# A change to a kernel

A Trainium2 kernel in raw Bass. Each change is traced through the code before it is run; then its result is given, and at the end why.

## The inputs

From the reference program:

~~~python
kernel_name = 'mk_cond_seq_d4_seqx_r4_2608f1'
~~~

The reference program's inputs, by name, type and shape:

~~~text
x: float32 [32, 64, 256]
cond_1024: float32 [32, 256]
mask_BxS_bf0: bool [32, 64]
L0_cond_w_adaln1: float32 [512, 256]
L0_cond_b_adaln1: float32 [512]
L0_cond_w_adaln2: float32 [512, 256]
L0_cond_b_adaln2: float32 [512]
L0_cond_wq: float32 [256, 256]
L0_cond_bq: float32 [256]
L0_cond_wk: float32 [256, 256]
L0_cond_bk: float32 [256]
L0_cond_wv: float32 [256, 256]
L0_cond_bv: float32 [256]
L0_cond_wo: float32 [256, 256]
L0_cond_bo: float32 [256]
L0_cond_w1: float32 [1024, 256]
L0_cond_b1: float32 [1024]
L0_cond_w2: float32 [256, 1024]
L0_cond_b2: float32 [256]
L1_cond_norm1_w: float32 [256]
L1_cond_norm1_b: float32 [256]
L1_cond_norm2_w: float32 [256]
L1_cond_norm2_b: float32 [256]
L1_cond_adaln1_W: float32 [256, 768]
L1_cond_adaln1_b: float32 [768]
L1_cond_adaln2_W: float32 [256, 768]
L1_cond_adaln2_b: float32 [768]
L1_cond_in_proj_W: float32 [256, 1024]
L1_cond_conv_w: float32 [512, 1, 4]
L1_cond_conv_b: float32 [512]
L1_cond_x_proj_W: float32 [512, 80]
L1_cond_dt_proj_W: float32 [16, 512]
L1_cond_dt_proj_b: float32 [512]
L1_cond_A_log: float32 [512, 32]
L1_cond_Dp: float32 [512]
L1_cond_out_proj_W: float32 [512, 256]
L1_cond_w1: float32 [256, 384]
L1_cond_w2: float32 [256, 384]
L1_cond_w3: float32 [384, 256]
L2_cond_Wqkv: float32 [256, 768]
L2_cond_Wproj: float32 [256, 256]
L2_cond_bproj: float32 [256]
L2_cond_W1: float32 [256, 1024]
L2_cond_b1: float32 [1024]
L2_cond_W2: float32 [1024, 256]
L2_cond_b2: float32 [256]
L2_cond_g1: float32 [256]
L2_cond_be1: float32 [256]
L2_cond_g2: float32 [256]
L2_cond_be2: float32 [256]
L2_cond_Wada: float32 [256, 1536]
L2_cond_bada: float32 [1536]
L3_cond_adaln_mamba_w: float32 [256, 768]
L3_cond_adaln_mamba_b: float32 [768]
L3_cond_adaln_mlp_w: float32 [256, 768]
L3_cond_adaln_mlp_b: float32 [768]
L3_cond_mlp_w1: float32 [256, 512]
L3_cond_mlp_w2: float32 [256, 512]
L3_cond_mlp_w3: float32 [512, 256]
L3_cond_fwd_in_w: float32 [256, 1024]
L3_cond_fwd_xproj_w: float32 [512, 640]
L3_cond_fwd_dt_bias: float32 [512]
L3_cond_fwd_A_log: float32 [512, 64]
L3_cond_fwd_D: float32 [512]
L3_cond_fwd_out_w: float32 [512, 256]
L3_cond_bwd_in_w: float32 [256, 1024]
L3_cond_bwd_xproj_w: float32 [512, 640]
L3_cond_bwd_dt_bias: float32 [512]
L3_cond_bwd_A_log: float32 [512, 64]
L3_cond_bwd_D: float32 [512]
L3_cond_bwd_out_w: float32 [512, 256]
~~~

## The kernel

This version passes the check below. Parts that the changes do not touch are left out, as marked.

~~~python
import itertools
from contextlib import ExitStack
import numpy as np
import concourse.bass as bass
from concourse import mybir
P = 128
D = 256
KC = D // P
BATCH, SEQ = 32, 64
TOKENS = BATCH * SEQ
T = 512
NBLK = TOKENS // T
BB = T // SEQ
# ... lines 14 to 18 left out
DI = 512
DC = DI // P
# ... lines 21 to 38 left out
VCONV = _at
NVEC = _at + 16
# ... lines 41 to 54 left out
SCALE, SHIFT, GATE = range(3)
# ... lines 56 to 62 left out
HIDDEN1 = 3
# ... lines 64 to 73 left out
def pipe_jobs3(r):
    run, head = 0 <= r < RUNS, r < RUNS - 1
    jobs = []
# ... lines 77 to 97 left out
    if head:
        jobs += [(f"dt{j}", DC, 3) for j in range(DC)] + [("bc", DC, 3 if closes(r) else 9)]
    if closes(r):
        jobs += [("down0", DC, 5)]
    if head:
        jobs += [("bt", 1, 3)] + [(f"dtx{t}", 1, 3) for t in range(TT)]
    return jobs
def pipe_jobs1(r):
    head, tail = r < RUNS - 1, r >= 2 and r % 2 == 0
    first, gated = r % 2 == 1 and head, r >= 3 and r % 2 == 1 or r == RUNS
    norms = tail or r % 2 == 1 and r > 0
    jobs = []
# ... lines 110 to 128 stand in the diff
    if gated:
        jobs += [("down0", HIDDEN1, 3), ("down1", HIDDEN1, 8)]
    elif head and r % 2:
        jobs[-1] = ("dt3", 1, 12)
    if 0 <= r and r % 2 == 0 and head:
        jobs += [(f"z{j}", KC, 3) for j in range(DC)]
    if head:
        jobs += [("bt", 1, 3)] + [(f"dtx{t}", 1, 3) for t in range(TT)]
    return jobs
class Plan:
    def __init__(self, jobs, stride, start, end):
# ... lines 140 to 147 left out
    def read(self, name, later):
        return self.piece(name, self.at[name][1] - 1) + later
class Pipe:
    def __init__(self, states, together, jobs, stride, starts):
        self.states, self.together, self.jobs = states, together, jobs
# ... lines 153 to 160 left out
PIPES = {1: Pipe(32, 2, pipe_jobs1, 1, lambda r: 2 if r % 2 else 12 if r >= 2 else 28),
         3: Pipe(64, 1, pipe_jobs3, 2, lambda r: 2 if r >= 3 and r % 2 else 13 if r >= 1 else 3)}
SKIPS = (17, 19, 21, 23)
def pipe_steps1():
    pe, act, dve, pool = [], [], [], []
    for r in range(-1, RUNS + 1):
        head, tail = r < RUNS - 1, r >= 2 and r % 2 == 0
        first, gated = r % 2 == 1 and head, r >= 3 and r % 2 == 1 or r == RUNS
# ... lines 169 to 173 left out
        if tail:
            a += ["yt"]
            v += ["yt"] + [f"ytb{j}" for j in range(DC)] + ["out0", "x0", "out1", "x1"]
        if head and r % 2 == 0:
            a += ["silu_x"]
        if norms:
            a += ["square"]
            v += ["mean", "normed"]
            g += ["scaled", "h"]
        if head and r % 2 == 0:
            a += ["bc"]
# ... lines 185 to 199 stand in the diff
            g += ["product0", "product1"]
        if gated:
            v += ["down0", "end0", "down1", "end1"]
        if 0 <= r and r % 2 == 0 and head:
            a += ["silu_z"]
# ... lines 205 to 208 left out
        for to, names in ((act, a), (dve, v), (pool, g)):
            to += [f"{n}@{r}" for n in names]
# ... lines 211 to 214 left out
        run, head = 0 <= r < RUNS, r < RUNS - 1
# ... lines 216 to 251 left out
        for to, names in ((act, a), (dve, v), (pool, g)):
# ... lines 253 to 334 left out
def build(nc, a, out, c_rows):
# ... lines 336 to 339 left out
    with ctx:
# ... lines 341 to 345 left out
        MOD = sb("modulation", [P, len(SITES), 3, KC, BATCH])
        VEC = sb("vectors", [P, NVEC])
# ... lines 348 to 356 left out
        SCR = sb("scratch", [P, 2048])
# ... lines 358 to 360 left out
        WC = sb("weights_c", [P, 15360])
        WORK = sb("work", [P, 21504])
        PS = ctx.enter_context(nc.psum_tensor("psum", [P, 8, T], f32))
        def region(base, at, *dims):
            n = int(np.prod(dims))
            v = base[:, at:at + n]
            if len(dims) == 1:
                return v
            names = "abcd"[:len(dims)]
            return v.rearrange(f"p ({' '.join(names)}) -> p {' '.join(names)}",
                               **{k: s for k, s in zip(names[1:], dims[1:])})
# ... lines 372 to 381 left out
        XC_A = region(WORK, 18432, KC, T)
        SQ_A = region(WORK, 19456, KC, T)
        RSTD_A = region(WORK, 20480, T)
        LN_A = (XC_A, SQ_A, RSTD_A)
        NEXT_A = (region(WORK, 9216, KC, T), region(WORK, 10240, KC, T), region(WORK, 20992, T))
# ... lines 387 to 392 stand in the diff
        SG1 = lambda r: region(WORK, 19456, HIDDEN1, T) if r < RUNS else region(WC, 6720, HIDDEN1, T)
        GLU1 = lambda r: region(WORK, 9216, HIDDEN1, T) if r < RUNS else region(WC, 13824, HIDDEN1, T)
        XDBL = region(WC, 6208, T)
        A1 = region(WC, 15168, DC, 32)
        AHEAD = {
# ... lines 398 to 439 left out
        W1 = dict(inp=region(WC, 0, KC, 2 * DI), bc=region(WC, 2048, DC, 80), dt=region(WC, 2368, DI),
                  out=region(WC, 2880, DC, D))
        WM1 = dict(w1=region(WC, 3904, KC, 384), w2=region(WC, 4672, KC, 384), w3=region(WC, 5440, HIDDEN1, D))
# ... lines 443 to 453 left out
        def vec(name, c):
            return ZERO[:, 0:1] if name is None else VEC[:, VCOL[name] + c:VCOL[name] + c + 1]
# ... lines 456 to 489 left out
        def _(sp):
# ... lines 491 to 637 left out
        def _(pe):
            def pipeline(l):
                pl, st, ss, buf = PIPES[l], pipe[l], scan_sems[l], AHEAD[l]
                mine = st["pe"]
                pe.wait_ge(dma_w[l], 16 * NW[l])
                def made(engine, name):
                    pe.wait_ge(st[engine].semaphore, st[engine].lead(name))
# ... lines 645 to 649 left out
                def first(wait):
                    return lambda k: wait() if k == 0 else None
# ... lines 652 to 658 left out
                    def product(name, readers, weights, moving, ready=None, rows=P):
                        bank = next(banks)
                        for k in range(len(moving)):
                            yield plan.piece(name, k)
                            if k == 0:
                                claim(bank, *readers)
                            if ready:
                                ready(k)
                            last = nc.tensor.matmul(PS[0:rows, bank, :], weights[k], moving[k],
                                                    start=(k == 0), stop=(k == len(moving) - 1))
                        last.then_inc(mine.sem(f"{name}@{r}"), 1)
# ... lines 670 to 679 left out
                def chunk(w, j):
                    return [w[:, k, j * P:(j + 1) * P] for k in range(w.shape[1])]
                def tail(r, product, turn, by, yt, w, loaded=None):
# ... lines 683 to 685 left out
                    def gated(k):
# ... lines 687 to 695 left out
                def mean(r, product, by, nb, ready=None):
# ... lines 697 to 706 left out
                def beside1(r):
                    product, turn, by = jobs_of(r)
                    head, ends = r < RUNS - 1, r >= 2 and r % 2 == 0
                    norm1, gated = r % 2 == 1 and head, r >= 3 and r % 2 == 1 or r == RUNS
                    norms = ends or r % 2 == 1 and r > 0
                    nb = (r + 1) // 2 % NBLK if r % 2 else r // 2 - 1
                    xs = [XS1[:, k, :] for k in range(DC)]
                    h = [H[:, k, :] for k in range(KC)]
                    h2 = [H1B[:, k, :] for k in range(KC)]
# ... lines 716 to 721 stand in the diff
                        yield from mean(r, product, by, nb, first(lambda: made("dve", f"x1@{r}")) if ends else None)
# ... lines 723 to 739 stand in the diff
                    if gated and not norm1:
# ... lines 741 to 748 stand in the diff
                    if head:
                        for j in range(DC):
                            yield from product(f"dt{j}", [by("dve", f"dt{j}")], [W1["dt"][0:32, j * P:(j + 1) * P]],
                                               [XDBL[0:32, :]], first(lambda: made("act", f"bc@{r}")))
                    if gated:
                        for c in range(KC):
                            yield from product(f"down{c}", [by("dve", f"end{c}")], chunk(WM1["w3"], c),
                                               [GLU1(r)[:, k, :] for k in range(HIDDEN1)],
                                               lambda k: made("dve", f"up{k}@{r}"))
                    if 0 <= r and r % 2 == 0 and head:
                        for j in range(DC):
                            yield from product(f"z{j}", [by("dve", f"z{j}")], chunk(W1["inp"], DC + j), h)
# ... lines 761 to 764 left out
                def beside3(r):
# ... lines 766 to 787 left out
                    def gates(*chunks):
                        for j in chunks:
                            yield from product(f"z{j}", [by("dve", f"z{j}")], chunk(W3["z"], j), h,
                                               first(lambda: pe.wait_ge(dma_wz, 16 * r)) if r > 0 else None)
# ... lines 792 to 943 left out
            def attention(l, following, preceding=None):
                st = steps[l]
                mine = st["pe"]
                def made(engine, name):
                    pe.wait_ge(st[engine].semaphore, st[engine].lead(name))
# ... lines 949 to 970 left out
                for i in range(-1 if l == 0 else 0, NBLK + 1):
                    now, mlp, nxt = 0 <= i < NBLK, i >= 1, i < NBLK
                    def by(engine, name):
                        return st[engine].semaphore, st[engine].lead(f"{name}@{i}")
                    def ahead(second, last):
                        name = second if l == 0 else last
                        while i == NBLK and name and pipe[l + 1]["pe"].next < pipe[l + 1]["pe"].place[f"{name}@-1"]:
                            next(following)
# ... lines 979 to 981 left out
                    def product(name, bank, reads, weights, moving, ready=None):
                        claim(bank, reads)
                        for k in range(len(moving)):
                            if ready:
                                ready(k)
                            last = nc.tensor.matmul(PS[:, bank, :], weights[k], moving[k],
                                                    start=(k == 0), stop=(k == len(moving) - 1))
                        last.then_inc(mine.sem(f"{name}@{i}"), 1)
# ... lines 990 to 1168 left out
        def _(act):
# ... lines 1170 to 1175 left out
            f(CSILU[:, :, :], COND[:, :, :], ACT.Silu).then_inc(cond_silu_ready, 1)
            act.wait_ge(const_ready, 1)
            def pipeline(l):
                pl, st, ss, buf = PIPES[l], pipe[l], scan_sems[l], AHEAD[l]
                mine = st["act"]
                def made(engine, name):
                    act.wait_ge(st[engine].semaphore, st[engine].lead(name))
# ... lines 1183 to 1186 left out
                def copy_sums(r, yt, done):
                    yield 9
                    made("pe", f"dtx3@{r - 2}")
                    act.wait_ge(ss["sum_done"], r * pl.states)
# ... lines 1191 to 1197 left out
                def deviation(r, plan, rstd, done):
                    yield plan.read("var", 2)
                    made("pe", f"var@{r}")
                    f(rstd, rstd, ACT.Ln, bias=EPSC[:, 0:1]).then_inc(done("var"), 1)
                    made("act", f"var@{r}")
                    f(rstd, rstd, ACT.Exp, scale=-0.5).then_inc(done("rstd"), 1)
                def gate(r, tensor, at, last, name, done, copied="act"):
                    yield at
                    made(copied, f"{last}@{r}")
                    tables(SILU)
                    f(tensor, tensor, ACT.Silu).then_inc(done(name), 1)
                    tables(EXP_LN)
# ... lines 1210 to 1216 left out
                def scaled_inputs(r, plan, bank, done):
                    for t in (0, 1):
                        yield plan.read(f"dtx{t}", 2)
                        made("pe", f"dtx{t}@{r}")
                        f(buf["dtx"][(r + 1) % 2][:, t, :], bank[f"dtx{t}"], ACT.Copy).then_inc(done(f"dtx{t}"), 1)
                def beside1(r):
                    plan, bank, done = jobs_of(r)
                    head, ends = r < RUNS - 1, r >= 2 and r % 2 == 0
                    norm1, gated = r % 2 == 1 and head, r >= 3 and r % 2 == 1 or r == RUNS
# ... lines 1226 to 1240 stand in the diff
                        if r >= 0:
                            act.wait_ge(crow_out[1], 16 * (r + 1))
# ... lines 1243 to 1250 stand in the diff
                        yield from silu_x(25, XC1, added)
                    if norms:
                        yield from square(r, plan, done)
                    if head and r % 2 == 0:
# ... lines 1255 to 1271 stand in the diff
                    if 0 <= r and r % 2 == 0 and head:
                        yield from gate(r, Z1, plan.read("z3", 5), "z3", "silu_z", done, "dve")
                    if head:
                        yield plan.read("bt", 2)
                        made("pe", f"bt@{r}")
# ... lines 1277 to 1280 left out
                        f(buf["b"][(r + 1) % 2], bank["bt"][:, 0:TT * 80].rearrange(
                            "p (t n) -> p t n", t=TT)[:, :, 16:48], ACT.Copy).then_inc(done("bt"), 1)
                        yield from scaled_inputs(r, plan, bank, done)
                def beside3(r):
                    plan, bank, done = jobs_of(r)
                    run, head = 0 <= r < RUNS, r < RUNS - 1
                    def copy(name, dst):
                        yield plan.read(name, 2)
                        made("pe", f"{name}@{r}")
                        f(dst, bank[name], ACT.Copy).then_inc(done(name), 1)
# ... lines 1291 to 1302 left out
                    if closes(r):
                        made("act", f"gate3@{r}")
                        f(SG3, SG3, ACT.Silu).then_inc(done("silu_g"), 1)
                    if head:
                        made("dve", f"in3@{r}")
                        f(XS3, XS3, ACT.Silu).then_inc(done("silu_x"), 1)
                    if run:
                        made("dve", f"z3@{r}")
                        f(Z3, Z3, ACT.Silu).then_inc(done("silu_z"), 1)
                    tables(EXP_LN)
                    if head:
# ... lines 1314 to 1318 left out
                        f(BCROW, bank["bc"], ACT.Copy).then_inc(done("bc"), 1)
# ... lines 1320 to 1323 left out
                        f(buf["b"][(r + 1) % 2], bank["bt"][:, 0:TT * 64].rearrange("p (t n) -> p t n", t=TT),
                          ACT.Copy).then_inc(done("bt"), 1)
                        yield from scaled_inputs(r, plan, bank, done)
                beside = beside1 if l == 1 else beside3
                def finish():
                    def done(name):
                        return mine.sem(name)
                    def bank_pair(first):
                        return PS[:, first:first + 2, :].rearrange("p b (j n) -> p (b j) n", n=T // 2)
                    act.wait_ge(ss["sum_done"], RUNS * pl.states)
                    for i in range(2):
                        f(YT3[:, 2 * i, :], PS[:, 2 * i, :], ACT.Copy).then_inc(done(f"yt_{i}"), 1)
# ... lines 1336 to 1338 left out
                    for i in range(2):
                        made("pe", f"var_{i}")
                        f(RSTD_L[:, HALF[i]], PS[:, 4 + i, 0:T // 2], ACT.Ln, bias=EPSC[:, 0:1]).then_inc(done(f"var_{i}"), 1)
                        made("act", f"var_{i}")
                        f(RSTD_L[:, HALF[i]], RSTD_L[:, HALF[i]], ACT.Exp, scale=-0.5).then_inc(done(f"rstd_{i}"), 1)
                    tables(SILU)
                    for i in range(2):
                        made("pe", f"gate_{i}")
                        f(SG_L[:, :, HALF[i]], bank_pair((6, 0)[i]), ACT.Silu).then_inc(done(f"silu_g_{i}"), 1)
                def decay_of(q):
# ... lines 1349 to 1353 left out
                    if q >= DECAYS:
                        act.wait_ge(ss["state_ready"], q - DECAYS + 1)
# ... lines 1356 to 1358 left out
                    f(seqs[:, :, lo:lo + SEQ - 1], dts[:, :, lo:lo + SEQ - 1], ACT.Exp,
                      scale=rate).then_inc(ss["decay_ready"], 1)
                def scale_input(s, t):
                    r, n = divmod(s, pl.states)
                    if t == 0 and s >= INPUTS:
                        act.wait_ge(ss["input_ready"], (s - INPUTS + 1) * DC)
# ... lines 1365 to 1369 left out
                    weight = buf["b"][r % 2][:, t, n:n + 1]
# ... lines 1371 to 1374 left out
                    if t < scaled:
                        last = f(buf["scaled"][s % INPUTS][t], buf["dtx"][r % 2][:, t, :], ACT.Copy, scale=weight)
                        if t == scaled - 1 and loaded:
                            last.then_inc(ss["scaled_ready"], 1)
                    elif not loaded:
                        f(buf["diagonal"][:, s // 2 % 2, s % 2, :], IDENT[:, :], ACT.Copy,
                          scale=weight).then_inc(ss["scaled_ready"], 1)
# ... lines 1382 to 1402 left out
            def attention(l, following, preceding=None):
# ... lines 1404 to 1406 left out
                for i in range(-1 if l == 0 else 0, NBLK + 1):
                    now, mlp, nxt = 0 <= i < NBLK, i >= 1, i < NBLK
                    def made(engine, name):
                        act.wait_ge(st[engine].semaphore, st[engine].lead(f"{name}@{i}"))
                    def done(name):
                        return mine.sem(f"{name}@{i}")
                    def ahead(second, last):
                        name = second if l == 0 else last
                        while i == NBLK and name and pipe[l + 1]["act"].next < pipe[l + 1]["act"].place[f"{name}@-1"]:
                            next(following)
# ... lines 1417 to 1419 left out
                    def project(name, dst, bank):
                        for c in range(KC):
                            made("pe", f"{name}{c}")
                            f(dst[:, c, :], PS[:, bank + c, :], ACT.Identity,
                              bias=vec(cfg["b" + name], c)).then_inc(done(f"{name}{c}"), 1)
                    def square(name, centred, to):
                        made("dve", f"{name}_centred")
                        f(to, centred, ACT.Square).then_inc(done(f"{name}_square"), 1)
                    def rsqrt(name, bank, rstd):
                        made("pe", f"{name}_var")
                        f(rstd, PS[:, bank, :], ACT.Ln, bias=EPSC[:, 0:1]).then_inc(done(f"{name}_var"), 1)
                        made("act", f"{name}_var")
                        f(rstd, rstd, ACT.Exp, scale=-0.5).then_inc(done(f"{name}_rstd"), 1)
# ... lines 1433 to 1442 left out
                    def turned(p):
                        made("pe", f"tr{p}")
                        f(PT[:, p % 2, :, :], PS[:, 2:4, :].rearrange("p a (h n) -> p (a h) n", n=P),
                          ACT.Copy).then_inc(done(f"pt{p}"), 1)
                    def outputs(p):
                        made("pe", f"av{p}")
                        for c in range(KC):
                            last = f(AO[:, c, p * P:(p + 1) * P], PS[:, 4, c * P:(c + 1) * P],
                                     ACT.Identity, bias=vec(cfg["bv"], c))
                        last.then_inc(done(f"o{p}"), 1)
                    def gelus(*chunks):
                        tables(GELU)
                        for j in chunks:
                            made("pe", f"up{j}")
                            f(G[l][:, j, :], PS[:, (6, 7, 5)[j % 3], :], ACT.Gelu,
                              bias=vec(cfg["b1"], j)).then_inc(done(f"gelu{j}"), 1)
                        tables(EXP_LN)
                    behind("yt")
                    if now:
                        project("k", KF, 0)
                    behind("square")
                    if mlp:
                        square("ln2", LN_A[0], LN_A[1])
                    ahead(None, "silu_x")
                    if now:
                        project("q", Q, 2)
                    if nxt:
                        square("next", NEXT_A[0], NEXT_A[1])
                    behind("rstd")
                    if mlp:
                        rsqrt("ln2", 7, LN_A[2])
                    if now:
# ... lines 1475 to 1518 left out
        def _(dve):
# ... lines 1520 to 1524 left out
            def pipeline(l):
                pl, st, ss, buf = PIPES[l], pipe[l], scan_sems[l], AHEAD[l]
                mine = st["dve"]
                def made(engine, name):
                    dve.wait_ge(st[engine].semaphore, st[engine].lead(name))
# ... lines 1530 to 1533 left out
                def by_sequence(ap):
                    return ap.rearrange("p (b s) -> p b s", s=SEQ)
                def zero_first(q):
                    col = SEQ - 1 if q // pl.steps % 2 else 0
                    v.memset(by_sequence(buf["decay"][q % DECAYS])[:, :, col:col + 1], 0.0).then_inc(ss["zeroed"], 1)
                def gated(r, plan, bank, done, name, total, c, b, site):
                    yield plan.read(name, 3)
                    made("pe", f"{name}@{r}")
                    gate = MOD[:, site, GATE, c, b * BB:(b + 1) * BB].unsqueeze(2).broadcast_to([P, BB, SEQ])
                    product, x = by_sequence(bank[name]), X[:, c, b * T:(b + 1) * T]
                    v.tensor_tensor(product, product, gate, ALU.mult).then_inc(done(name), 1)
# ... lines 1545 to 1547 left out
                def tail(r, plan, bank, done, yt, z, z_made, b, between=()):
                    yield 9
                    made("pe", f"dtx3@{r - 2}")
                    dve.wait_ge(ss["sum_done"], r * pl.states)
# ... lines 1552 to 1555 left out
                    for j in range(DC):
# ... lines 1557 to 1559 left out
                        v.tensor_tensor(YG[:, j, :], bank[f"ytb{j}"], z[:, j, :], ALU.mult).then_inc(done(f"ytb{j}"), 1)
                    for c in range(KC):
                        yield from gated(r, plan, bank, done, f"out{c}", f"x{c}", c, b, 2 * l)
                def centre(r, plan, bank, done, nb):
                    yield plan.read("mean", 3)
                    made("pe", f"mean@{r}")
                    v.tensor_tensor(XC, X[:, :, nb * T:(nb + 1) * T],
                                    bank["mean"].unsqueeze(1).broadcast_to([P, KC, T]),
                                    ALU.subtract).then_inc(done("mean"), 1)
                def normed(r, plan, bank, done):
# ... lines 1570 to 1572 left out
                    v.tensor_tensor(XC, XC, bank["var"].unsqueeze(1).broadcast_to([P, KC, T]),
                                    ALU.mult).then_inc(done("normed"), 1)
                def rectify(r, plan, bank, done, bias):
                    for j in range(DC):
                        yield plan.read(f"dt{j}", 3)
                        made("pe", f"dt{j}@{r}")
                        v.tensor_scalar(buf["dt"][(r + 1) % 2][:, j, :], bank[f"dt{j}"], vec(bias, j), None,
                                        ALU.add).then_inc(done(f"dt{j}"), 1)
                def scaled_inputs(r, plan, bank, done):
                    for t in (2, 3):
# ... lines 1583 to 1612 stand in the diff
                    norm1, mlp = r % 2 == 1 and head, r >= 3 and r % 2 == 1 or r == RUNS
                    norms = ends or r % 2 == 1 and r > 0
                    nb = (r + 1) // 2 % NBLK if r % 2 else r // 2 - 1
                    if ends:
                        yield from tail(r, plan, bank, done, YT1(r), Z1, f"silu_z@{r - 2}", nb)
                    if norms:
# ... lines 1619 to 1626 stand in the diff
                            made("pe", f"up{j}@{r}")
                            made("act", f"silu_g@{r}")
                            v.tensor_tensor(GLU1(r)[:, j, :], SG1(r)[:, j, :], bank[f"up{j}"],
                                            ALU.mult).then_inc(done(f"up{j}"), 1)
                    if head:
                        yield from rectify(r, plan, bank, done, "L1_cond_dt_proj_b")
                    if mlp:
                        for c in range(KC):
                            yield from gated(r, plan, bank, done, f"down{c}", f"end{c}", c, r // 2 - 1, 3)
# ... lines 1636 to 1644 left out
                def beside3(r):
# ... lines 1646 to 1659 left out
                    def gates(*chunks):
                        for j in chunks:
                            yield from copy(f"z{j}", Z3[:, j, :], f"ytb{j}@{r}" if r >= 1 else None)
# ... lines 1663 to 1679 left out
                    if closes(r):
                        for j in range(DC):
# ... lines 1682 to 1684 left out
                            v.tensor_tensor(GLU3[:, j, :], SG3[:, j, :], bank[f"up{j}"],
                                            ALU.mult).then_inc(done(f"up{j}"), 1)
# ... lines 1687 to 1693 left out
                def finish():
                    b = NBLK - 1
                    def done(name):
                        return mine.sem(name)
# ... lines 1698 to 1701 left out
                    def residual(name, total, i, bank, site):
                        made("pe", f"{name}_{i}")
                        seqs = slice(b * BB + i * BB // 2, b * BB + (i + 1) * BB // 2)
                        gate = MOD[:, site, GATE, :, seqs].unsqueeze(3).broadcast_to([P, KC, BB // 2, SEQ])
                        product = PS[:, bank, :].rearrange("p (c b s) -> p c b s", c=KC, s=SEQ)
                        v.tensor_tensor(product, product, gate, ALU.mult).then_inc(done(f"{name}_{i}"), 1)
                        made("dve", f"{name}_{i}")
                        x = X[:, :, b * T + i * T // 2:b * T + (i + 1) * T // 2]
                        v.tensor_tensor(x, x, halved(PS[:, bank, :]), ALU.add).then_inc(done(f"{total}_{i}"), 1)
                    dve.wait_ge(ss["sum_done"], RUNS * pl.states)
# ... lines 1712 to 1714 left out
                    for i in range(2):
                        made("pe", f"ytb_{i}")
                        v.tensor_tensor(YG[:, :, HALF[i]], bank_pair(4 + 2 * i), Z3[:, :, HALF[i]],
                                        ALU.mult).then_inc(done(f"ytb_{i}"), 1)
# ... lines 1719 to 1725 left out
                    for i in range(2):
                        made("act", f"rstd_{i}")
                        made("pool", f"scaled_{i}")
                        v.tensor_tensor(XC_L[:, :, HALF[i]], XC_L[:, :, HALF[i]],
                                        RSTD_L[:, HALF[i]].unsqueeze(1).broadcast_to([P, KC, T // 2]),
                                        ALU.mult).then_inc(done(f"normed_{i}"), 1)
                    for i in range(2):
                        made("pe", f"up_{i}")
                        made("act", f"silu_g_{i}")
                        v.tensor_tensor(GLU_L[:, :, HALF[i]], SG_L[:, :, HALF[i]], bank_pair(2 + 2 * i),
                                        ALU.mult).then_inc(done(f"up_{i}"), 1)
# ... lines 1737 to 1742 left out
                for q in range(pl.scans):
# ... lines 1744 to 1756 left out
                    if q > 0 and soon < pl.scans and soon % pl.steps < DECAYS:
                        dve.wait_ge(ss["state_ready"], q)
# ... lines 1759 to 1770 left out
            def attention(l, following, preceding=None):
# ... lines 1772 to 1807 left out
                for i in range(-1 if l == 0 else 0, NBLK + 1):
                    now, mlp, nxt = 0 <= i < NBLK, i >= 1, i < NBLK
                    upcoming = 2 * l if i + 1 < NBLK else 2 * l + 2
                    def made(engine, name, at=i):
                        dve.wait_ge(st[engine].semaphore, st[engine].lead(f"{name}@{at}"))
                    def done(name):
                        return mine.sem(f"{name}@{i}")
                    def ahead(second, last):
                        name = second if l == 0 else last
                        while i == NBLK and name and pipe[l + 1]["dve"].next < pipe[l + 1]["dve"].place[f"{name}@-1"]:
                            next(following)
# ... lines 1819 to 1821 left out
                    def residual(total, source, at, c, bank, bias, gate):
# ... lines 1823 to 1828 left out
                        by_sequence = MOD[:, gate, GATE, c, (i - 1) * BB:i * BB].unsqueeze(2).broadcast_to([P, BB, SEQ])
                        v.scalar_tensor_tensor(out=seqs(PS[:, bank, :]), in0=seqs(PS[:, bank, :]), scalar=bias,
                                               in1=by_sequence, op0=ALU.add,
                                               op1=ALU.mult).then_inc(done(f"{total}{c}_gated"), 1)
# ... lines 1833 to 1838 left out
                    def add_chunks(name, of, to):
                        v.tensor_tensor(to[:, 0, :], of[:, 0], of[:, 1], ALU.add).then_inc(done(name), 1)
                    def normed(name, h, rstd):
                        made("act", f"{name}_rstd")
                        made("dve", f"{name}_scaled")
                        v.tensor_tensor(h, h, rstd.unsqueeze(1).broadcast_to([P, KC, T]),
                                        ALU.mult).then_inc(done(f"{name}_normed"), 1)
# ... lines 1846 to 1849 left out
                    def seen(p):
# ... lines 1851 to 1853 left out
                        v.scalar_tensor_tensor(
                            out=s, in0=PS[:, 0:2, :].rearrange("p c (h m) -> p (c h) m", m=SEQ),
                            scalar=float(HD) ** -0.5, in1=add.unsqueeze(1).broadcast_to([P, HEADS, SEQ]),
                            op0=ALU.mult, op1=ALU.add).then_inc(done(f"seen{p}"), 1)
# ... lines 1858 to 1870 left out
                        if l == 0 and i == 0:
                            site_made(s, (7, 6, 5)[s % 3])
                    behind("mean")
                    if mlp:
                        for c, bank in enumerate((7, 3)):
# ... lines 1876 to 1882 stand in the diff
                        n = (i + 1) % NBLK
                        add_chunks("next_added", X[:, :, n * T:(n + 1) * T], NEXT_A[1])
                    if mlp:
                        centre("ln2", LN_A[0], 5, i - 1)
                        ahead("conv1_3", "in3")
                    if nxt:
                        centre("next", NEXT_A[0], 4, (i + 1) % NBLK)
                    behind("normed")
                    if mlp:
                        if l == 0 and i == NBLK:
                            site_made(6, 4)
                        made("act", "ln2_square")
                        add_chunks("ln2_squares", LN_A[1], LN_A[1])
                        v.tensor_tensor(both(H2), both(LN_A[0]), wide(2 * l + 1, SCALE, i - 1),
                                        ALU.mult).then_inc(done("ln2_scaled"), 1)
# ... lines 1898 to 1919 left out
                    if nxt:
                        v.tensor_tensor(both(NEXT_A[0]), both(NEXT_A[0]), wide(upcoming, SCALE, (i + 1) % NBLK),
                                        ALU.mult).then_inc(done("next_scaled"), 1)
# ... lines 1923 to 1960 left out
        def _(pool):
# ... lines 1962 to 1969 left out
            def pipeline(l):
                pl, st, ss, buf = PIPES[l], pipe[l], scan_sems[l], AHEAD[l]
                mine = st["pool"]
                halves = (slice(0, 2), slice(2, 4))
                def made(engine, name):
                    pool.wait_ge(st[engine].semaphore, st[engine].lead(name))
# ... lines 1976 to 1979 left out
                def skip(r, done):
                    at = VCOL["L1_cond_Dp" if l == 1 else f"L3_cond_{DIRS[r % 2]}D"]
                    for i, two in enumerate(halves):
# ... lines 1983 to 1985 left out
                        g.tensor_tensor(buf["xs"][:, two, :], buf["xs"][:, two, :],
                                        VEC[:, at + 2 * i:at + 2 * i + 2].unsqueeze(2).broadcast_to([P, 2, T]),
                                        ALU.mult).then_inc(done(f"skip{i}"), 1)
                def add_halves(name, of, done):
                    g.tensor_tensor(SQ[:, 0, :], of[:, 0, :], of[:, 1, :], ALU.add).then_inc(done(name), 1)
                def norm(r, plan, done, site, to, nb, free, later=None):
# ... lines 1992 to 2000 left out
                    g.tensor_tensor(sequences(XC), sequences(XC), wide(site, SCALE, nb),
                                    ALU.mult).then_inc(done("scaled"), 1)
# ... lines 2003 to 2014 left out
                def beside1(r):
                    plan, head, ends = pl.plans[r], r < RUNS - 1, r >= 2 and r % 2 == 0
                    norm1 = r % 2 == 1 and 0 < r
                    nb = (r + 1) // 2 % NBLK if r % 2 else r // 2 - 1
                    def done(name):
                        return mine.sem(f"{name}@{r}")
# ... lines 2021 to 2033 left out
                    def done(name):
                        return mine.sem(f"{name}@{r}")
# ... lines 2036 to 2088 left out
                    def made(engine, name):
                        pool.wait_ge(st[engine].semaphore, st[engine].lead(f"{name}@{i}"))
# ... lines 2091 to 2163 left out
~~~

## The check

Each version is built for the chip and then run in the instruction-level simulator with its race detector on. The run must end, and the outputs must be finite and agree with the reference within bounds. A version can fail by a data race, a semaphore race, a deadlock, NaN or inf, wrong values, a read of memory that it has not written, or a refusal by the build. The simulator fills memory that was never written with NaN and refuses most reads of bytes that still belong to an earlier tile.

## Change 1, to the kernel above

~~~diff
--- before.py
+++ after.py
@@ -110,19 +110,22 @@
     if tail:
         jobs += [(f"ytb{j}", 1, 3) for j in range(DC)] + [(f"out{c}", DC, 3) for c in range(KC)]
     if norms:
-        jobs += [("mean", KC, 3 if gated or tail and head else 10)]
+        jobs += [("mean", KC, 3 if gated and not first or tail and head else 9)]
     if head and r % 2 == 0:
         jobs += [("bc", DC, 3)]
     if r == RUNS:
         jobs += [("var", KC, 10)]
-    if gated:
-        jobs += [(f"gate{j}", KC, 3) for j in range(HIDDEN1)]
+    gates = [(f"gate{j}", KC, 3) for j in range(HIDDEN1)]
+    if gated and not first:
+        jobs += gates
     if r < RUNS and norms:
-        jobs += [("var", KC, 3 if tail or gated and not first else 16)]
+        jobs += [("var", KC, 3 if tail or gated and not first else 12)]
     if gated and not first:
         jobs += [(f"up{j}", KC, 3) for j in range(HIDDEN1)]
     if first:
-        jobs += [(f"in{j}", KC, 7) for j in range(DC - 1)] + [("in3", KC, 14 if gated else 12), ("bc", DC, 3)]
+        jobs += [(f"in{j}", KC, 5) for j in range(DC - 1)] + [("in3", KC, 3 if gated else 14)]
+        jobs += gates[:-1] + [("gate2", KC, 9)] if gated else []
+        jobs += [("bc", DC, 3)]
         jobs += [(f"up{j}", KC, 3) for j in range(HIDDEN1)] if gated else []
     if head:
         jobs += [(f"dt{j}", 1, 4) for j in range(DC)]
@@ -185,15 +188,17 @@
         if r == RUNS:
             a += ["var", "rstd"]
         ups = [f"up{j}" for j in range(HIDDEN1)] if gated else []
-        if gated:
-            a += [f"gate{j}" for j in range(HIDDEN1)] + ([] if first else ["silu_g"])
+        gates = [f"gate{j}" for j in range(HIDDEN1)] if gated else []
+        if gated and not first:
+            a += gates + ["silu_g"]
         if not first:
             v += ups
         if r < RUNS and norms:
             a += ["var", "rstd"]
         if first:
-            v += [f"conv{j}_{i}" for j in range(DC) for i in (0, 1, 3, 2, 4, 5, 6, 7)] + ups
-            a += (["silu_g"] if gated else []) + ["silu_x", "bc"]
+            v += [f"conv{j}_{k}" for j in range(DC) for k in (1, 2, 3)]
+            v += [f"back{j}_{k}" for j in range(DC) for k in (1, 2, 3)] + ups
+            a += [f"tap{j}" for j in range(DC)] + gates + (["silu_g"] if gated else []) + ["silu_x", "bc"]
         if head:
             a += ["softplus"]
             v += [f"dt{j}" for j in range(DC)]
@@ -387,6 +392,7 @@
         TMP_A = region(SCR, 1024, T)
         KEYADD = region(SCR, 0, BATCH // 2, SEQ)
         H1B = region(WORK, 0, KC, T)
+        RAW1 = region(SCR, 0, DC, T)
         Z1, XS1, XC1 = (region(WORK, o, DC, T) for o in (1024, 3072, 5120))
         SOFT1 = region(WORK, 19456, DC, T)
         YT1 = lambda r: region(WORK, 19456, TT, DI) if r < RUNS else region(WC, 6720, TT, DI)
@@ -716,6 +722,10 @@
                     def low_rank():
                         yield from product("bc", [by("act", "bc")], [W1["bc"][:, k, :] for k in range(DC)], xs,
                                            first(lambda: made("act", f"silu_x@{r}")), 80)
+                    def gates(normed_in):
+                        for j in range(HIDDEN1):
+                            yield from product(f"gate{j}", [by("act", f"gate{j}")], chunk(WM1["w1"], j), h2,
+                                               first(lambda: made("pool", f"h@{normed_in}")))
                     if ends:
                         yield from tail(r, product, turn, by, YT1(r), W1["out"])
                     if norms:
@@ -723,17 +733,13 @@
                     if head and r % 2 == 0:
                         yield from low_rank()
                     if r < RUNS:
-                        if gated:
-                            for j in range(HIDDEN1):
-                                yield from product(f"gate{j}", [by("act", f"gate{j}")], chunk(WM1["w1"], j), h2,
-                                                   first(lambda: made("pool", f"h@{r - 1}")))
+                        if gated and not norm1:
+                            yield from gates(r - 1)
                         if norms:
                             yield from variance(r, product, by)
                     else:
                         yield from variance(r, product, by)
-                        for j in range(HIDDEN1):
-                            yield from product(f"gate{j}", [by("act", f"gate{j}")], chunk(WM1["w1"], j), h2,
-                                               first(lambda: made("pool", f"h@{r}")))
+                        yield from gates(r)
                     def up():
                         for j in range(HIDDEN1):
                             yield from product(f"up{j}", [by("dve", f"up{j}")], chunk(WM1["w2"], j), h2)
@@ -741,8 +747,10 @@
                         yield from up()
                     if norm1:
                         for j in range(DC):
-                            yield from product(f"in{j}", [by("dve", f"conv{j}_7")], chunk(W1["inp"], j), h,
+                            yield from product(f"in{j}", [by("act", f"tap{j}")], chunk(W1["inp"], j), h,
                                                first(lambda: h_made(r)))
+                        if gated:
+                            yield from gates(r - 1)
                         yield from low_rank()
                         if gated:
                             yield from up()
@@ -1226,15 +1234,29 @@
                     norms = ends or r % 2 == 1 and r > 0
                     def silu_x(at, source, ready):
                         yield at
-                        ready()
                         tables(SILU)
                         if gated and r < RUNS:
                             made("act", f"gate2@{r}")
                             f(SG1(r), SG1(r), ACT.Silu).then_inc(done("silu_g"), 1)
-                        for j in range(DC):
-                            last = f(XS1[:, j, :], source[:, j, :], ACT.Silu, bias=vec("L1_cond_conv_b", j))
-                        last.then_inc(done("silu_x"), 1)
+                        ready()
+                        f(XS1, source, ACT.Silu).then_inc(done("silu_x"), 1)
                         tables(EXP_LN)
+                    def taps(j):
+                        yield plan.read(f"in{j}", 2)
+                        made("pe", f"in{j}@{r}")
+                        if r >= 0 and j == 0:
+                            act.wait_ge(ss["skip_added"], r + 1)
+                        col = VCONV + j * 4 + 3
+                        f(RAW1[:, j, :], bank[f"in{j}"], ACT.Copy)
+                        for to in (XS1, XC1):
+                            last = f(to[:, j, :], bank[f"in{j}"], ACT.Identity, bias=vec("L1_cond_conv_b", j),
+                                     scale=VEC[:, col:col + 1])
+                        last.then_inc(done(f"tap{j}"), 1)
+                    def gates():
+                        for j in range(HIDDEN1):
+                            yield plan.read(f"gate{j}", 2)
+                            made("pe", f"gate{j}@{r}")
+                            f(SG1(r)[:, j, :], bank[f"gate{j}"], ACT.Copy).then_inc(done(f"gate{j}"), 1)
                     def low_rank():
                         yield plan.read("bc", 2)
                         made("pe", f"bc@{r}")
@@ -1243,8 +1265,9 @@
                         f(XDBL[0:80, :], bank["bc"][0:80, :], ACT.Copy).then_inc(done("bc"), 1)
                     def added():
                         act.wait_ge(ss["skip_added"], r + 1)
+                        made("dve", f"back3_3@{r - 1}")
                     def convolved():
-                        made("dve", f"conv3_7@{r}")
+                        made("dve", f"conv3_3@{r}")
                     if ends:
                         yield from copy_sums(r, YT1(r), done)
                     if head and r % 2 == 0:
@@ -1255,17 +1278,17 @@
                         yield from low_rank()
                     if r == RUNS:
                         yield from deviation(r, plan, bank["var"], done)
-                    if gated:
-                        for j in range(HIDDEN1):
-                            yield plan.read(f"gate{j}", 2)
-                            made("pe", f"gate{j}@{r}")
-                            f(SG1(r)[:, j, :], bank[f"gate{j}"], ACT.Copy).then_inc(done(f"gate{j}"), 1)
-                        if not norm1:
-                            yield from gate(r, SG1(r), plan.read("gate2", 4), "gate2", "silu_g", done)
+                    if gated and not norm1:
+                        yield from gates()
+                        yield from gate(r, SG1(r), plan.read("gate2", 4), "gate2", "silu_g", done)
                     if r < RUNS and norms:
                         yield from deviation(r, plan, bank["var"], done)
                     if norm1:
-                        yield from silu_x(plan.read("in3", 7), XS1, convolved)
+                        for j in range(DC):
+                            yield from taps(j)
+                        if gated:
+                            yield from gates()
+                        yield from silu_x(plan.read("gate2", 4) if gated else plan.read("in3", 8), XS1, convolved)
                         yield from low_rank()
                     if head:
                         yield from softplus(r, plan, done)
@@ -1583,30 +1606,27 @@
                         yield plan.read(f"dtx{t}", 3)
                         made("pe", f"dtx{t}@{r}")
                         v.tensor_copy(buf["dtx"][(r + 1) % 2][:, t, :], bank[f"dtx{t}"]).then_inc(done(f"dtx{t}"), 1)
-                def convolve(r, plan, bank, done, j):
-                    x = by_sequence(bank[f"in{j}"])
-                    for shift in range(4):
-                        col = VCONV + j * 4 + 3 - shift
-                        weight = VEC[:, col:col + 1]
-                        yield plan.read(f"in{j}", 3 + shift)
-                        totals = (XS1[:, j, :], XC1[:, j, :])
-                        if shift == 0:
-                            made("pe", f"in{j}@{r}")
-                            if r >= 0:
-                                dve.wait_ge(ss["skip_added"], r + 1)
-                            v.tensor_scalar(totals[0], bank[f"in{j}"], weight, None,
-                                            ALU.mult).then_inc(done(f"conv{j}_0"), 1)
-                            v.tensor_scalar(by_sequence(totals[1])[:, :, SEQ - 1:SEQ], x[:, :, SEQ - 1:SEQ], weight, None,
-                                            ALU.mult).then_inc(done(f"conv{j}_1"), 1)
-                            continue
-                        for d in (1, 0) if shift == 1 else (0, 1):
-                            i = 2 * shift + d
-                            made("dve", f"conv{j}_{ {2: 3, 3: 0, 5: 3}.get(i, i - 2) }@{r}")
-                            to, plus = by_sequence(totals[d]), by_sequence(totals[0 if i == 3 else d])
-                            inside = slice(0, SEQ - shift) if d else slice(shift, SEQ)
-                            of = x[:, :, shift:SEQ] if d else x[:, :, 0:SEQ - shift]
-                            v.scalar_tensor_tensor(out=to[:, :, inside], in0=of, scalar=weight, in1=plus[:, :, inside],
-                                                   op0=ALU.mult, op1=ALU.add).then_inc(done(f"conv{j}_{i}"), 1)
+                def shifted(back, j, shift):
+                    col = VCONV + j * 4 + 3 - shift
+                    inside = slice(0, SEQ - shift) if back else slice(shift, SEQ)
+                    x, to = by_sequence(RAW1[:, j, :]), by_sequence((XC1 if back else XS1)[:, j, :])[:, :, inside]
+                    of = x[:, :, shift:SEQ] if back else x[:, :, 0:SEQ - shift]
+                    return v.scalar_tensor_tensor(out=to, in0=of, scalar=VEC[:, col:col + 1], in1=to,
+                                                  op0=ALU.mult, op1=ALU.add)
+                def convolve(r, plan, done):
+                    for j in range(DC):
+                        for shift in (1, 2, 3):
+                            yield plan.read(f"in{j}", 3 + shift)
+                            made("act", f"tap{j}@{r}")
+                            if shift > 1:
+                                made("dve", f"conv{j}_{shift - 1}@{r}")
+                            shifted(False, j, shift).then_inc(done(f"conv{j}_{shift}"), 1)
+                    for j in range(DC):
+                        for shift in (1, 2, 3):
+                            yield plan.read("in3", 6 + 3 * j + shift)
+                            if shift > 1:
+                                made("dve", f"back{j}_{shift - 1}@{r}")
+                            shifted(True, j, shift).then_inc(done(f"back{j}_{shift}"), 1)
                 def beside1(r):
                     plan, bank, done = jobs_of(r)
                     head, ends = r < RUNS - 1, r >= 2 and r % 2 == 0
@@ -1619,8 +1639,7 @@
                         yield from centre(r, plan, bank, done, nb)
                         yield from normed(r, plan, bank, done)
                     if norm1:
-                        for j in range(DC):
-                            yield from convolve(r, plan, bank, done, j)
+                        yield from convolve(r, plan, done)
                     if mlp:
                         for j in range(HIDDEN1):
                             yield plan.read(f"up{j}", 3)
@@ -1876,7 +1895,7 @@
                             residual("x", "proj", i - 1, c, bank, vec(cfg["bo"], c), site(0))
                         made("dve", "x1")
                         add_chunks("ln2_added", X[:, :, (i - 1) * T:i * T], LN_A[1])
-                        ahead("conv0_7", "in1")
+                        ahead("conv0_3", "in1")
                     if nxt:
                         if l == 0 and i + 1 < NBLK:
                             dve.wait_ge(dma_x[i + 1], 16)
~~~

### Trace

1. Hunks in order.
   - `pipe_jobs1`: for gated odd runs with `first` true the gate matmuls move after `in3`, and gaps change (mean 9, var 12, in 5).
   - `pipe_steps1`: Act gains `tap{j}`, with the gates after the taps. DVE loses `conv{j}_0..7` and gains `conv{j}_1..3` and `back{j}_1..3`.
   - `RAW1 = region(SCR, 0, DC, T)` is new.
   - PE: a `gates` helper is added, and the `in{j}` bank is claimed against `by("act", f"tap{j}")`.
   - Act: `taps` copies the `in` bank to RAW1 and writes the weighted, biased tap into XS1 and XC1. `silu_x` becomes one unbiased call, and `added`/`convolved` wait on new names.
   - DVE: `shifted` and the new `convolve` read RAW1 from SBUF.
   - Attention, DVE: `ahead("conv0_7", "in1")` becomes `ahead("conv0_3", "in1")`.

2. RAW1 extent. DC*T = 4*512 = 2048 columns, and SCR is `[P, 2048]`, so it fits exactly. It overlaps KEYADD (16*64 = 1024 columns from 0) and TMP_A (1024 to 1536), which attention uses. Their uses at the last attention trip are in omitted lines, so that overlap is undecided.

3. Timetable. Taking the jobs in the order listed, a gated odd run (r = 3) gives: mean; var; in0 to in3; the gates; bc; the ups; dt; down0; down1; bt; dtx.
   Act emits tap0 two slots after `in0`'s last piece; whether that is before or after the largest value of `SKIPS`, 23, depends on the omitted `Plan`. The moved `act.wait_ge(ss["skip_added"], r + 1)` has to stand after the Act work that the scans up to those steps need; the lines that would show it are omitted. For r = -1 that wait is skipped.

4. Do emission and listed order agree?
   - Act list on an odd gated run: var, rstd, tap0..3, gate0..2, silu_g, silu_x, bc. Its code emits `deviation`, `taps`, `gates()`, `silu_x` (silu_g first), `low_rank`, which agrees.
   - DVE list: conv, back, ups, dt. Its code emits `convolve`, ups, `rectify`, which agrees. The last back comes before up0.
   - At r = RUNS the gates follow var on both sides.

5. Arithmetic and reuse. The bias is now added once in each total through `ACT.Identity` with `bias=vec("L1_cond_conv_b", j)`, and the Silu drops it, so the values match in form. Shift weights use `col = VCONV + j*4 + 3 - shift`, as before.
   RAW1 is rewritten at r after the reads `back*@r-2`. Act has already waited `made("dve", f"back3_3@{r - 1}")` inside the even run between, which closes that write-after-read. DVE no longer reads the `in` bank, and its release comes from the last of three in-order Act reads.
   The operands are legal: Act reads PSUM and writes fp32 SBUF, while `shifted` has both tensor inputs in SBUF over all partitions.

6. New cross-engine edge at r = -1. The old convolution waited only on PE: `made("pe", f"in{j}@{r}")`. The new one has `made("act", f"tap{j}@{r}")`, so DVE now depends on Act work of the same run. Run -1 is pulled forward into attention 0 by `ahead`, separately on PE, Act and DVE. Question: does Act issue `tap0@-1` as early as DVE needs it?

7. DVE at l = 0, i = NBLK = 4 (`mlp` true, `now` false, `nxt` false). It issues the residual, `made("dve", "x1")` and `add_chunks("ln2_added", ...)`, then `ahead("conv0_3", "in1")`. With l = 0, `name = second = "conv0_3"`. The loop runs `next(following)` while `pipe[1]["dve"].next < place["conv0_3@-1"]`.
   At r = -1 both `tail` and `norms` are false, so the DVE list begins conv0_1, conv0_2, conv0_3. The loop cannot end before conv0_1 and conv0_2 have been issued. conv0_1 carries the wait for `tap0@-1`.
   Only after that does the code reach `centre("ln2", LN_A[0], 5, i - 1)`. The VectorE queue is strict FIFO, as the Trainium skill's PSUM page states, so this centre cannot overtake a blocked conv0_1.

8. Act at the same trip. After its helpers the code runs `behind("yt")`, `if now` (false), `behind("square")`, then `square("ln2", LN_A[0], LN_A[1])`. That last call begins with `made("dve", "ln2_centred")`.
   For attention 0 `preceding` defaults to None, and `behind` takes names of a closing run; its body is omitted. The first printed Act `ahead` comes later, and is `ahead(None, "silu_x")`. With l = 0 its name is None, and `while i == NBLK and name and ...` advances nothing. Any further `ahead` calls in Act's omitted lines come after `square("ln2")` in Act's order. The only printed place for `tap0@-1` is `taps(0)` inside the following pipeline, behind that square.

9. Could an earlier trip have issued the tap? `ahead` is guarded by `i == NBLK`, so trips -1 to 3 issue none of run -1. Could DVE stop short of the wait? Only if the place of conv0_3 were 0 or already reached, and two DVE names precede it in run -1. Could PE break the chain? PE can supply `in0@-1` but not the tap, which is an Act instruction.
   The cycle is: DVE conv0_1@-1 waits for Act tap0@-1; tap0 stands behind Act's ln2 square at i = 4; that square waits for DVE `ln2_centred`; `ln2_centred` stands behind conv0_1. Every link is program order on one queue or a semaphore wait, so no timing avoids it.

10. Remaining place. `ahead("conv1_3", "in3")` still names an existing step, now the last conv step of chunk 1, so there is no missing key there. It would carry the same kind of dependency on tap1.

11. Weighing. The possible overlap of RAW1 with attention scratch cannot be decided from the printed lines, and the cycle of step 9 comes before the first pipeline run can complete. The forecast is a hang at the end of attention 0: the DVE convolution of run -1 waits for an Act tap queued behind Act work that needs a later DVE instruction.

Verdict before the run: it deadlocks (chance of passing: 6 in 100).

### Result

The version deadlocked.

~~~text
DeadlockException: Deadlock detected!
simulate(): machine quiescent with 20 timeline(s) still parked — deadlock:
  core 0 I-2873: parked on SemWait { wait: SyncWait { sync_type: semaphore, id: 129, ant_name: Some("dve_steps0"), wait_mode: sem_ge_imm, wait_value: Some(145), wait_reg: None }, receive_overhead_ns: 12 }
  core 0 I-36394: parked on SemWait { wait: SyncWait { sync_type: semaphore, id: 129, ant_name: Some("dve_steps0"), wait_mode: sem_ge_imm, wait_value: Some(144), wait_reg: None }, receive_overhead_ns: 8 }
  core 0 I-47153: parked on SemWait { wait: SyncWait { sync_type: semaphore, id: 136, ant_name: Some("act_pipe1"), wait_mode: sem_ge_imm, wait_value: Some(1), wait_reg: None }, receive_overhead_ns: 7 }
[cut]
~~~

## Trying a fix

Step 9 found it: the DVE wait for `tap0@-1` is `act_pipe1` at 1; the `dve_steps0` waits for 144 and 145 are likely the square and `ln2_var` behind it. The message is cut. Taps must follow Act's square, and `conv0` must follow `centre`.

~~~diff
--- before.py
+++ after.py
@@ -1487,5 +1487,5 @@
                     if mlp:
                         square("ln2", LN_A[0], LN_A[1])
-                    ahead(None, "silu_x")
+                    ahead("tap1", "silu_x")
                     if now:
                         project("q", Q, 2)
@@ -1896,5 +1896,5 @@
                         made("dve", "x1")
                         add_chunks("ln2_added", X[:, :, (i - 1) * T:i * T], LN_A[1])
-                        ahead("conv0_3", "in1")
+                        ahead(None, "in1")
                     if nxt:
                         if l == 0 and i + 1 < NBLK:
@@ -1904,5 +1904,5 @@
                     if mlp:
                         centre("ln2", LN_A[0], 5, i - 1)
-                        ahead("conv1_3", "in3")
+                        ahead("conv0_3", "in3")
                     if nxt:
                         centre("next", NEXT_A[0], 4, (i + 1) % NBLK)
~~~

`centre` now precedes `conv0_1@-1`, so Act's square can pass and `tap0@-1` follows it before `rsqrt`. The old DVE places show that `in0` and `in1` come before the variance product. Taps 0 and 1 write only the `KEYADD` half of `SCR`, idle in trip 4. Risks are left-out `ahead` calls, bank claims on later taps, and `TMP_A` under `RAW1` once tap 2 runs. These leave a moderate chance. Chance of passing: 57 in 100.

The patched version passed the check.

The patch cures the cycle: it passed, but was not run on a chip. No run tested its hunks singly. "Taps must follow Act's square" and "`conv0` must follow `centre`" are false: at r = -1 `taps` waits only for PE, which fed the old convolution before `centre`. By the waits shown, taps pulled ahead of the square would let `conv0` stay before `centre`. Taps 0 and 1 also write XS1 and XC1. `KEYADD` being idle was a guess at left-out lines. DVE gives up `conv0` before `centre` and the stop at `conv1_3`.

## Why change 1 failed

The deciding rule comes from the code: each queue's program order plus its semaphore waits. The Trainium skill states that the ScalarE and VectorE queues are strict FIFO, so a chip would hang too (not run).

The kernel before the change had a DVE call at the same place, `ahead("conv0_7", "in1")`, but at r = -1 the only other engine its conv steps waited on was PE, through `made("pe", f"in{j}@{r}")`.

The trace in hindsight. The forecast was right. Steps 7 to 9 decided it.

Step 4 is false in one detail: "Act list on an odd gated run: var, rstd, tap0..3". `norms` is true there, so the list begins with `square`; likewise "DVE list: conv, back, ups, dt" leaves out `mean` and `normed` before it. Both lists also stop early: Act's goes on with `softplus`, and DVE's with `down0`, `end0`, `down1` and `end1`. The order agreement still holds for the steps compared.

Step 3 gives only the order of the jobs: their slots are set in the omitted `Plan`, and its use of `SKIPS` is a guess. Step 9's "PE can supply" rests on omitted PE lines, but the kernel before the change passed with DVE waiting for `in0@-1` at the same place.

Step 10's tap1 concern was sound by the printed order: `ln2_squares` stands behind that DVE call, and in the changed code tap1 stands behind Act's `rsqrt`, which waits for PE's `ln2_var`. That this product waits for `ln2_squares` is inferred from left-out PE lines, and no run tested the call alone. Step 2's RAW1 overlap doubt is settled for the simulator only, since the patched version keeps RAW1.

To carry over. When a change gives a step pulled forward by `ahead` on one engine a new producer on another engine, check that the producer's queue issues it before any wait that depends, directly or through another engine, on work behind the pulled step.
